# A change to a kernel

A Trainium2 kernel in Tile for eight cores. Each change is traced through the code before it is run; then its result is given, and at the end why.

## The inputs

From the reference program:

~~~python
kernel_name = 'mk_seq_preln_d1_jaxref_r4_6a69b6'
~~~

The reference program's inputs, by name, type and shape, before any split over the cores:

~~~text
L0_attn_x: bfloat16 [2, 1024, 512]
L0_attn_w_qkv: bfloat16 [512, 1536]
L0_attn_w_out: bfloat16 [512, 512]
L0_attn_decay_param: bfloat16 [16]
L0_ffn_gate_w: bfloat16 [512, 8]
L0_ffn_w_gate: bfloat16 [8, 512, 352]
L0_ffn_w_up: bfloat16 [8, 512, 352]
L0_ffn_w_down: bfloat16 [8, 352, 512]
L0_ffn_sw_gate: bfloat16 [512, 704]
L0_ffn_sw_up: bfloat16 [512, 704]
L0_ffn_sw_down: bfloat16 [704, 512]
~~~

## The kernel

This version passes the check below.

~~~python
import math
from contextlib import ExitStack
import numpy as np
import ml_dtypes
import concourse.bass as bass
from concourse import mybir
from concourse.replica_groups import get_cc_xor_peer_info
BF = mybir.dt.bfloat16
F32 = mybir.dt.float32
ACT = mybir.ActivationFunctionType
ALU = mybir.AluOpType
AX = mybir.AxisListType
GROUPS = [list(range(8))]
H = 16
E = 8
CAP = 96
HALF = 64
SL = [slice(0, HALF), slice(CAP - HALF, CAP)]
EPS = 1e-5
def input_shard_spec():
    return {"L0_attn_x": ("core_a", ("core_b", "hbm"), None)}
def _consts():
    p = np.arange(128)[:, None]
    f = np.arange(128)[None, :]
    tdiff = np.maximum(f - p, 0)
    before = (p < f)
    slot1 = np.broadcast_to(np.arange(1, HALF + 1)[None, :], (128, HALF))
    slotm = np.broadcast_to(-1 - np.arange(CAP - HALF, CAP)[None, :], (128, HALF))
    tail = np.concatenate([np.broadcast_to(255 - p, (128, 1)), np.broadcast_to(127 - p, (128, 1))], 1)
    t1 = np.broadcast_to(np.arange(1, 257)[None, :], (128, 256))
    h8 = (p % 8 == np.arange(8)[None, :])
    iota8 = np.broadcast_to(np.arange(8)[None, :], (128, 8))
    own = np.broadcast_to((np.arange(16)[:, None] % 8 == np.arange(8)[None, :]).reshape(1, 128), (128, 128))
    limit = np.broadcast_to(np.repeat([HALF, HALF, CAP], 8)[None, :], (128, 24))
    parts = [("tdiff", tdiff), ("tail", tail), ("own", own), ("h8", h8), ("t1", t1),
             ("before", before), ("slot1", slot1), ("slotm", slotm), ("iota8", iota8), ("limit", limit)]
    off, cols = {}, []
    n = 0
    for name, a in parts:
        a = np.asarray(a, np.float32)
        off[name] = (n, n + a.shape[1])
        n += a.shape[1]
        cols.append(a)
    return np.concatenate(cols, 1).astype(ml_dtypes.bfloat16), off
def _carry_consts():
    c = np.zeros((8, 72, 2), np.float32)
    c[:, 64:, 0] = -128.0
    for pid in range(8):
        for r in range(8):
            ok = r < pid and r // 4 == pid // 4
            c[pid, r * 8:(r + 1) * 8, 0] = 256.0 * (pid - 1 - r) if ok else 0.0
            c[pid, r * 8:(r + 1) * 8, 1] = 0.0 if ok else -30000.0
    return c
def kernel(tc, ins, outs):
    nc = tc.nc
    out = outs[0]
    x_d = ins["L0_attn_x"][0]
    cst, off = _consts()
    cst_d = nc.inline_tensor(cst, name="cst_tab")
    car_d = nc.inline_tensor(_carry_consts(), name="carry_tab")
    NC_ = cst.shape[1]
    pid = nc.sync.partition_id()
    with ExitStack() as ctx:
        ctx.enter_context(tc.manual_schedule())
        wp = ctx.enter_context(tc.tile_pool(name="w", bufs=1))
        ap = ctx.enter_context(tc.tile_pool(name="a", bufs=1))
        sp = ctx.enter_context(tc.tile_pool(name="s", bufs=2))
        ps = ctx.enter_context(tc.psum_pool(name="ps", bufs=1, reuse_waits="tile"))
        att_ctx = ctx.enter_context(ExitStack())
        at = att_ctx.enter_context(tc.tile_pool(name="at", bufs=1))
        def mm(shape, name, dt=F32):
            return ps.tile(shape, dt, name=name, tag="mm", bufs=4)
        x = ap.tile([128, 2, 512], BF, name="x")
        cs = ap.tile([128, NC_], BF, name="cs")
        dp = ap.tile([128, H], BF, name="dp")
        wq3 = [wp.tile([128, 4, 512], BF, name=f"wqkv{n}") for n in range(3)]
        car = ap.tile([72, 2], F32, name="car")
        wo = wp.tile([128, 4, 512], BF, name="wo")
        gw = wp.tile([128, 4, 8], BF, name="gw")
        swg = wp.tile([128, 4, 704], BF, name="swg")
        swu = wp.tile([128, 4, 704], BF, name="swu")
        swd = wp.tile([128, 6, 512], BF, name="swd")
        wgu = wp.tile([128, E, 2, 4, 352], BF, name="wgu")
        wdn = wp.tile([128, E, 3, 512], BF, name="wdn")
        wg = [wgu[:, e, 0] for e in range(E)]
        wu = [wgu[:, e, 1] for e in range(E)]
        wd = [wdn[:, e] for e in range(E)]
        def C(name, rows=128):
            a, b = off[name]
            return cs[0:rows, a:b]
        def pk(d):
            return d.rearrange("(p k) n -> p k n", k=4)
        def ts(i):
            return slice(i * 128, (i + 1) * 128)
        etab = ap.tile([128, 8], F32, name="etab")
        epst = ap.tile([128, 1], F32, name="epst")
        mhalf = ap.tile([128, 1], F32, name="mhalf")
        zero = at.tile([128, 512], BF, name="zero")
        ident = ap.tile([128, 128], BF, name="ident")
        c0 = off["t1"][0]
        c1 = off["before"][0]
        nc.sync.dma_start(out=x[:, 0, :], in_=x_d[0:128, :])
        nc.scalar.dma_start(out=x[:, 1, :], in_=x_d[128:256, :])
        nc.gpsimd.dma_start(out=dp[:], in_=ins["L0_attn_decay_param"][None, :].broadcast_to([128, H]))
        nc.gpsimd.dma_start(out=cs[:, 0:c0], in_=cst_d[:, 0:c0])
        nc.scalar.preload_act_table_set("natural_log_exp_and_others")
        wqkv_d = pk(ins["L0_attn_w_qkv"])
        nc.sync.dma_start(out=wq3[1][:], in_=wqkv_d[:, :, 512:1024])
        nc.sync.dma_start(out=wq3[2][:], in_=wqkv_d[:, :, 1024:1536])
        nc.sync.dma_start(out=wq3[0][:], in_=wqkv_d[:, :, 0:512])
        nc.sync.dma_start(out=cs[:, c0:c1], in_=cst_d[:, c0:c1])
        nc.sync.dma_start(out=car[:], in_=car_d[bass.ds(pid, 1), :, :].rearrange("a p c -> (a p) c"))
        nc.sync.dma_start(out=wo[:], in_=ins["L0_attn_w_out"].rearrange("(k p) n -> p k n", p=128))
        nc.sync.dma_start(out=swg[:], in_=pk(ins["L0_ffn_sw_gate"]))
        s_all = ap.tile([72, 2, 512], BF, name="s_all")
        ex_ctx = ctx.enter_context(ExitStack())
        cc = ex_ctx.enter_context(tc.collective(replica_groups=GROUPS, shared_outs=[s_all[0:64]], sems=1))
        cc.wait_entry_barrier(synchronizes=[])
        nc.vector.memset(zero[:], 0.0)
        nc.vector.memset(etab[:], math.e)
        nc.vector.memset(epst[:], EPS)
        nc.vector.memset(mhalf[:], -0.5)
        nc.gpsimd.memset(ident[:], 0.0)
        nc.gpsimd.affine_select(out=ident[:], in_=ident[:], pattern=[[1, 128]], compare_op=ALU.not_equal,
                                fill=1.0, base=0, channel_multiplier=-1)
        def warm(n, cols=512):
            junk = mm([128, 512], "junk")
            for _ in range(n):
                nc.tensor.matmul(out=junk[:, 0:cols], lhsT=zero[:, 0:128], rhs=zero[:, 0:cols], start=True, stop=True)
        def stats(srcs, name, between=None):
            st = sp.tile([128, len(srcs), 6], F32, name=f"st{name}")
            for n, s in enumerate(srcs):
                nc.vector.bn_stats(out=st[:, n, :], in_=s)
                if between:
                    between(n)
            mv = sp.tile([128, 2], F32, name=f"mv{name}")
            nc.vector.bn_aggr(out=mv[:], in_=st[:])
            return mv
        def rstd(mv, name, eng="act"):
            rs = sp.tile([128, 1], F32, name=f"rs{name}")
            if eng == "act":
                nc.scalar.activation(out=rs[:], in_=mv[:, 1:2], func=ACT.Ln, bias=epst[:])
                nc.scalar.activation(out=rs[:], in_=rs[:], func=ACT.Exp, scale=-0.5)
            else:
                nc.gpsimd.tensor_scalar(out=rs[:], in0=mv[:, 1:2], scalar1=EPS, scalar2=None, op0=ALU.add)
                nc.gpsimd.tensor_tensor(out=rs[:], in0=rs[:], in1=mhalf[:], op=ALU.pow)
            return rs
        def ln_apply(dst, src, mv, rs):
            nc.vector.tensor_scalar(out=dst, in0=src, scalar1=mv[:, 0:1], scalar2=rs[:], op0=ALU.subtract, op1=ALU.mult)
        def transpose4(src, parts=1):
            sv = src.rearrange("t (p k) -> t k p", k=4)
            tps = [mm([128, 4 // parts, 128], "tp", BF) for _ in range(parts)]
            for k in range(4):
                nc.tensor.transpose(out=tps[k * parts // 4][:, k % (4 // parts), :], in_=sv[:, k, :], identity=ident[:])
            return tps
        def split_copy(dst, tps):
            nc.scalar.activation(out=dst[:, 0:2, :], in_=tps[0][:], func=ACT.Copy)
            nc.vector.tensor_copy(out=dst[:, 2:4, :], in_=tps[1][:])
        xn = ap.tile([128, 2, 512], BF, name="xn")
        xnT = [ap.tile([128, 4, 128], BF, name=f"xnT{i}") for i in range(2)]
        kvk = [at.tile([128, H, 2, 32], BF, name=f"kvk{i}") for i in range(2)]
        kf = [kvk[i][:].rearrange("p (g h) a c -> p g (h a c)", g=2) for i in range(2)]
        xn2 = [ap.tile([128, 512], BF, name=f"xn2_{i}") for i in range(2)]
        xn2Ta = ap.tile([128, 4, 256], BF, name="xn2T")
        xn2T = [xn2Ta[:, :, ts(i)] for i in range(2)]
        def proj(i, n, pt=None, ks=range(4)):
            pt = pt or mm([128, 512], "pt")
            for k in ks:
                nc.tensor.matmul(out=pt[:], lhsT=xnT[i][:, k, :], rhs=wq3[n][:, k, :], start=(k == 0), stop=(k == 3))
            return pt
        def phi_exp(z):
            ez = sp.tile([128, 512], BF, name="ez")
            nc.scalar.activation(out=ez[:], in_=z[:], func=ACT.Exp)
            return ez
        def phi_dve(dst, z, ez):
            nc.vector.tensor_scalar(out=ez[:], in0=ez[:], scalar1=1.0, scalar2=None, op0=ALU.min)
            h32 = lambda t: t[:].rearrange("p (h c) -> p h c", c=32)
            nc.vector.scalar_tensor_tensor(out=dst, in0=h32(z), scalar=0.0, in1=h32(ez), op0=ALU.max, op1=ALU.add)
        warm(8)
        dpf = ap.tile([128, H], F32, name="dpf")
        ab = ap.tile([128, H], F32, name="ab")
        ab2 = ap.tile([128, H], F32, name="ab2")
        lnd = ap.tile([128, H], F32, name="lnd")
        mv0 = stats([x[:, 0, :]], "a")
        rs0 = rstd(mv0, "a")
        mv1 = stats([x[:, 1, :]], "a")
        rs1 = rstd(mv1, "a")
        ln_apply(xn[:, 0, :], x[:, 0, :], mv0, rs0)
        tp0 = transpose4(xn[:, 0, :], 2)
        nc.vector.tensor_scalar(out=ab[:], in0=dp[:], scalar1=-1.0, scalar2=None, op0=ALU.mult)
        nc.vector.tensor_scalar(out=dpf[:], in0=dp[:], scalar1=0.0, scalar2=None, op0=ALU.min)
        nc.vector.tensor_tensor(out=ab[:], in0=ab[:], in1=dp[:], op=ALU.max)
        ln_apply(xn[:, 1, :], x[:, 1, :], mv1, rs1)
        nc.scalar.activation(out=ab2[:], in_=ab[:], func=ACT.Exp, scale=-1.0)
        nc.scalar.activation(out=ab2[:], in_=ab2[:], func=ACT.Ln, bias=1.0)
        split_copy(xnT[0], tp0)
        nc.vector.tensor_tensor(out=lnd[:], in0=dpf[:], in1=ab2[:], op=ALU.subtract)
        tp1 = transpose4(xn[:, 1, :])[0]
        nc.scalar.activation(out=xnT[1][:], in_=tp1[:], func=ACT.Copy)
        kp0 = proj(0, 1)
        kp1 = proj(1, 1)
        Dt = at.tile([128, H, 128], BF, name="Dt")
        Df = at.tile([128, H, 128], F32, name="Df")
        De = at.tile([128, H, 128], BF, name="De")
        dendf = ap.tile([128, 2, H], F32, name="dendf")
        dend = ap.tile([128, 2, H], BF, name="dend")
        dendm = ap.tile([128, 2, H, 8], BF, name="dendm")
        def dfull(g, eng):
            hs = slice(g * 8, g * 8 + 8)
            eng.tensor_tensor(out=Df[:, hs, :], in0=C("tdiff")[:, None, :].broadcast_to([128, 8, 128]),
                              in1=lnd[:, hs][:, :, None].broadcast_to([128, 8, 128]), op=ALU.mult)
        def dmask(g):
            hs = slice(g * 8, g * 8 + 8)
            nc.gpsimd.affine_select(out=Dt[:, hs, :], in_=De[:, hs, :], pattern=[[0, 8], [1, 128]], compare_op=ALU.is_ge,
                                    fill=0.0, base=0, channel_multiplier=-1)
        for j in range(2):
            nc.gpsimd.tensor_tensor(out=dendf[:, j, :], in0=lnd[:], in1=C("tail")[:, j:j + 1].broadcast_to([128, H]), op=ALU.mult)
        dfull(0, nc.gpsimd)
        dfull(1, nc.vector)
        l64 = ap.tile([72, 2], F32, name="l64")
        lsel = ap.tile([72, 2, 8], F32, name="lsel")
        cb = ap.tile([72, 2], F32, name="cb")
        coef = ap.tile([72, 2, 256], BF, name="coef")
        nc.vector.tensor_tensor(out=lsel[:], in0=lnd[0:72, :].rearrange("p (g h) -> p g h", g=2),
                                in1=C("h8", 72)[:, None, :].broadcast_to([72, 2, 8]), op=ALU.mult)
        nc.scalar.activation(out=dend[:], in_=dendf[:], func=ACT.Exp)
        nc.vector.tensor_reduce(out=l64[:], in_=lsel[:], axis=AX.X, op=ALU.add)
        for j in range(2):
            nc.gpsimd.tensor_tensor(out=dendm[:, j], in0=dend[:, j, :][:, :, None].broadcast_to([128, H, 8]),
                                    in1=C("own").rearrange("p (h j) -> p h j", j=8), op=ALU.mult)
        nc.gpsimd.tensor_scalar(out=cb[:], in0=l64[:], scalar1=car[:, 0:1], scalar2=car[:, 1:2], op0=ALU.mult, op1=ALU.add)
        ek0 = phi_exp(kp0)
        phi_dve(kvk[0][:, :, 1, :], kp0, ek0)
        vp0 = proj(0, 2)
        ek1 = phi_exp(kp1)
        phi_dve(kvk[1][:, :, 1, :], kp1, ek1)
        vp1 = proj(1, 2)
        nc.scalar.activation(out=De[:, 8:16, :], in_=Df[:, 8:16, :], func=ACT.Exp)
        nc.scalar.activation(out=De[:, 0:8, :], in_=Df[:, 0:8, :], func=ACT.Exp)
        for i, vp in enumerate((vp0, vp1)):
            nc.vector.tensor_tensor(out=kvk[i][:, :, 0, :], in0=kvk[i][:, :, 1, :],
                                    in1=vp[:].rearrange("p (h c) -> p h c", c=32), op=ALU.mult)
        dmask(1)
        dmask(0)
        Pw = [ap.tile([128, E, CAP], BF, name=f"Pw{i}") for i in range(2)]
        ones = ap.tile([128, 128], BF, name="ones")
        for i, rest in ((0, slice(HALF, CAP)), (1, slice(0, CAP - HALF))):
            nc.gpsimd.memset(Pw[i][:, :, rest], 0.0)
        nc.gpsimd.memset(ones[:], 1.0)
        q = [at.tile([128, H, 32], BF, name=f"q{i}") for i in range(2)]
        s_me = ap.tile([8, 2, 512], BF, name="s_me")
        run = [ps.tile([128, 512], F32, name=f"run{j}", tag=f"run{j}", bufs=1) for j in range(4)]
        def end_state(js, res):
            for n, (dj, j) in enumerate(js):
                for g in range(2):
                    for h in range(8):
                        nc.tensor.matmul(out=res[g][:, h * 64:(h + 1) * 64], lhsT=dendm[:, dj, g * 8 + h, :],
                                         rhs=kf[j][:, g, h * 64:(h + 1) * 64], start=(n == 0 and h == 0),
                                         stop=(n == len(js) - 1), skip_group_check=True)
            return res
        def diag(i, g):
            for h in range(8):
                nc.tensor.matmul(out=run[i * 2 + g][:, h * 64:(h + 1) * 64], lhsT=Dt[:, g * 8 + h, :],
                                 rhs=kf[i][:, g, h * 64:(h + 1) * 64], start=(h == 0), stop=False, skip_group_check=True)
        qp0 = proj(0, 0, ks=range(3))
        se = end_state([(0, 0), (1, 1)], [mm([8, 512], "s_end") for _ in range(2)])
        def coefs(g):
            nc.scalar.activation(out=coef[:, g, :], in_=C("t1", 72), func=ACT.Exp, scale=l64[:, g:g + 1], bias=cb[:, g:g + 1])
        coefs(0)
        nc.vector.tensor_copy(out=s_me[:, 0, :], in_=se[0][:])
        gate = nc.scalar.activation(out=s_me[:, 1, :], in_=se[1][:], func=ACT.Copy)
        inc = cc.remote_dma_broadcast_einops(s_all[0:64], s_me[:], remote_sem=cc.sems[0], repeat="R p g f -> S (R p) g f")
        cc.wait_inc(cc.sems[0], inc, acquire=[s_all[0:64]])
        ex_ctx.close()
        proj(0, 0, qp0, [3])
        eq0 = phi_exp(qp0)
        coefs(1)
        first = nc.sync.dma_start(out=gw[:], in_=pk(ins["L0_ffn_gate_w"]))
        tc.add_manual_dep(first.ins, gate.ins.name, mybir.DependencyInfo(mybir.DependencyClass.Sync, mybir.DependencyReason.DATA),
                          reason="exchange goes first")
        nc.sync.dma_start(out=cs[:, c1:], in_=cst_d[:, c1:])
        nc.sync.dma_start(out=swu[:], in_=pk(ins["L0_ffn_sw_up"]))
        nc.sync.dma_start(out=swd[:, 0:4, :], in_=ins["L0_ffn_sw_down"][0:512, :].rearrange("(c p) n -> p c n", p=128))
        nc.sync.dma_start(out=swd[0:96, 4:6, :], in_=ins["L0_ffn_sw_down"][512:704, :].rearrange("(c p) n -> p c n", p=96))
        for e in range(E):
            nc.sync.dma_start(out=wg[e][:], in_=pk(ins["L0_ffn_w_gate"][e]))
            nc.sync.dma_start(out=wu[e][:], in_=pk(ins["L0_ffn_w_up"][e]))
        for e in range(E):
            nc.sync.dma_start(out=wd[e][:, 0:2, :], in_=ins["L0_ffn_w_down"][e, 0:256, :].rearrange("(c p) n -> p c n", p=128))
            nc.sync.dma_start(out=wd[e][:, 2, :], in_=ins["L0_ffn_w_down"][e, 224:352, :])
        phi_dve(q[0][:], qp0, eq0)
        qp1 = proj(1, 0)
        rq1 = at.tile([128, 512], BF, name="rq1")
        eq1 = phi_exp(qp1)
        nc.scalar.activation(out=rq1[:], in_=qp1[:], func=ACT.Relu)
        diag(0, 1)
        diag(0, 0)
        def carry(i):
            rows = 72 if i else 64
            for g in range(2):
                nc.tensor.matmul(out=run[i * 2 + g][:], lhsT=coef[0:rows, g, ts(i)], rhs=s_all[0:rows, g, :],
                                 start=False, stop=True, skip_group_check=True)
        carry(0)
        diag(1, 1)
        s0 = end_state([(1, 0)], [mm([8, 512], "s_end") for _ in range(2)])
        diag(1, 0)
        warm(3)
        rkv = [at.tile([128, H, 32], BF, name=f"rkv{i}") for i in range(2)]
        qk = [at.tile([128, H, 32], F32, name=f"qk{i}") for i in range(2)]
        un = [at.tile([128, H, 32], BF, name=f"un{i}") for i in range(2)]
        att = [at.tile([128, H, 32], BF, name=f"att{i}") for i in range(2)]
        den = [at.tile([128, H], F32, name=f"den{i}") for i in range(2)]
        aT = [at.tile([128, 4, 128], BF, name=f"aT{i}") for i in range(2)]
        def q_times(i, g):
            hs = slice(g * 8, g * 8 + 8)
            r4 = run[i * 2 + g][:].rearrange("p (h a c) -> p h a c", a=2, c=32)
            nc.vector.tensor_tensor(out=qk[i][:, hs, :], in0=q[i][:, hs, :], in1=r4[:, :, 1, :], op=ALU.mult)
            nc.scalar.activation(out=rkv[i][:, hs, :], in_=r4[:, :, 0, :], func=ACT.Copy)
        def q_kv(i, g, eng):
            hs = slice(g * 8, g * 8 + 8)
            eng.tensor_tensor(out=un[i][:, hs, :], in0=rkv[i][:, hs, :], in1=q[i][:, hs, :], op=ALU.mult)
        def den_sum(i):
            nc.vector.tensor_reduce(out=den[i][:], in_=qk[i][:], axis=AX.X, op=ALU.add)
        def den_max(i):
            nc.vector.tensor_scalar(out=den[i][:], in0=den[i][:], scalar1=1e-6, scalar2=None, op0=ALU.max)
        def den_inv(i):
            nc.vector.reciprocal(out=den[i][:], in_=den[i][:])
        def attend(i, g):
            hs = slice(g * 8, g * 8 + 8)
            nc.vector.tensor_tensor(out=att[i][:, hs, :], in0=un[i][:, hs, :], in1=den[i][:, hs][:, :, None].broadcast_to([128, 8, 32]), op=ALU.mult)
        acc = [None, None]
        def att_T(i, g):
            tp = mm([128, 2, 128], "tp", BF)
            sv = att[i][:].rearrange("p h c -> p (h c)")
            for k in range(2):
                nc.tensor.transpose(out=tp[:, k, :], in_=sv[:, (g * 2 + k) * 128:(g * 2 + k + 1) * 128], identity=ident[:])
            if i:
                nc.vector.tensor_copy(out=aT[i][:, g * 2:g * 2 + 2, :], in_=tp[:])
            else:
                nc.scalar.activation(out=aT[i][:, g * 2:g * 2 + 2, :], in_=tp[:], func=ACT.Copy)
        def residual(i):
            acc[i] = [ps.tile([128, 256], F32, name=f"acc{i}{n}", tag=f"run{i * 2 + n}", bufs=1) for n in range(2)]
            for n in range(2):
                nc.tensor.matmul(out=acc[i][n][:], lhsT=ident[:], rhs=x[:, i, n * 256:n * 256 + 256], start=True, stop=False, skip_group_check=True)
        def out_proj(i, g):
            for n in range(2):
                for k in (g * 2, g * 2 + 1):
                    nc.tensor.matmul(out=acc[i][n][:], lhsT=aT[i][:, k, :], rhs=wo[:, k, n * 256:n * 256 + 256], start=False, stop=(k == 3), skip_group_check=True)
        def ln2_apply(i, mv, rs):
            nb = sp.tile([128, 1], F32, name="nb")
            nc.vector.scalar_tensor_tensor(out=nb[:], in0=mv[:, 0:1], scalar=-1.0, in1=rs[:], op0=ALU.mult, op1=ALU.mult)
            nc.scalar.activation(out=xn2[i][:, 256:512], in_=acc[i][1][:], func=ACT.Identity, scale=rs[:], bias=nb[:])
            ln_apply(xn2[i][:, 0:256], acc[i][0][:], mv, rs)
        nc.vector.tensor_scalar(out=eq1[:], in0=eq1[:], scalar1=1.0, scalar2=None, op0=ALU.min)
        q_times(0, 0)
        q_kv(0, 0, nc.gpsimd)
        q_times(0, 1)
        q_kv(0, 1, nc.gpsimd)
        for g in range(2):
            nc.scalar.activation(out=s_all[64:72, g, :], in_=s0[g][:], func=ACT.Copy)
        carry(1)
        den_sum(0)
        den_max(0)
        den_inv(0)
        attend(0, 0)
        attend(0, 1)
        att_T(0, 0)
        residual(0)
        att_T(0, 1)
        out_proj(0, 0)
        out_proj(0, 1)
        warm(4)
        for g, eng in ((0, nc.vector), (1, nc.gpsimd)):
            cols = slice(g * 256, g * 256 + 256)
            eng.tensor_tensor(out=q[1][:, g * 8:g * 8 + 8, :].rearrange("p h c -> p (h c)"), in0=eq1[:, cols], in1=rq1[:, cols], op=ALU.add)
        q_times(1, 0)
        q_kv(1, 0, nc.gpsimd)
        q_times(1, 1)
        q_kv(1, 1, nc.gpsimd)
        den_sum(1)
        den_max(1)
        mv = stats([a[:] for a in acc[0]], "b", lambda n: n and den_inv(1))
        nm = sp.tile([128, 1], F32, name="nm")
        nc.vector.tensor_scalar(out=nm[:], in0=mv[:, 0:1], scalar1=-1.0, scalar2=None, op0=ALU.mult)
        r0 = rstd(mv, "b")
        nb0 = sp.tile([128, 1], F32, name="nb")
        nc.scalar.activation(out=nb0[:], in_=nm[:], func=ACT.Copy, scale=r0[:])
        for n in range(2):
            nc.scalar.activation(out=xn2[0][:, n * 256:n * 256 + 256], in_=acc[0][n][:], func=ACT.Identity, scale=r0[:], bias=nb0[:])
        attend(1, 0)
        attend(1, 1)
        att_T(1, 0)
        residual(1)
        att_T(1, 1)
        mx = ap.tile([128, 2, 8], F32, name="mx")
        ix = ap.tile([128, 2, 8], mybir.dt.uint32, name="ix")
        ixf = ap.tile([128, 2, 2], F32, name="ixf")
        pr = ap.tile([128, 2, 8], F32, name="pr")
        sm = ap.tile([128, 2], F32, name="sm")
        lg = ap.tile([128, 2, 8], F32, name="lg")
        sel = [ap.tile([128, 8], BF, name=f"sel{i}") for i in range(2)]
        pw = ap.tile([128, 2, 8], BF, name="pw")
        qs = [ap.tile([128, 8], BF, name=f"qs{i}") for i in range(2)]
        P = [ap.tile([128, E, CAP], BF, name=f"P{i}") for i in range(2)]
        def logits(i):
            lp = mm([128, 8], "lp")
            for k in range(4):
                nc.tensor.matmul(out=lp[:], lhsT=xn2T[i][:, k, :], rhs=gw[:, k, :], start=(k == 0), stop=(k == 3))
            nc.vector.tensor_copy(out=lg[:, i, :], in_=lp[:])
        def choose(i):
            nc.vector.max(out=mx[:, i, :], in_=lg[:, i, :])
            nc.vector.max_index(out=ix[:, i, :], in_max=mx[:, i, :], in_values=lg[:, i, :])
            nc.vector.tensor_copy(out=ixf[:, i, :], in_=ix[:, i, 0:2])
            s0 = sp.tile([128, 8], BF, name="s0")
            nc.vector.tensor_scalar(out=s0[:], in0=C("iota8"), scalar1=ixf[:, i, 0:1], scalar2=None, op0=ALU.is_equal)
            nc.vector.scalar_tensor_tensor(out=sel[i][:], in0=C("iota8"), scalar=ixf[:, i, 1:2], in1=s0[:], op0=ALU.is_equal, op1=ALU.add)
        def weights(i):
            nc.gpsimd.tensor_tensor(out=pr[:, i, :], in0=lg[:, i, :], in1=mx[:, i, 0:1].broadcast_to([128, 8]), op=ALU.subtract)
            nc.gpsimd.tensor_tensor(out=pr[:, i, :], in0=etab[:], in1=pr[:, i, :], op=ALU.pow)
            nc.vector.tensor_reduce(out=sm[:, i:i + 1], in_=pr[:, i, :], axis=AX.X, op=ALU.add)
            nc.vector.reciprocal(out=sm[:, i:i + 1], in_=sm[:, i:i + 1])
            nc.vector.tensor_scalar(out=pw[:, i, :], in0=pr[:, i, :], scalar1=sm[:, i:i + 1], scalar2=None, op0=ALU.mult)
        def slots(i):
            pp = mm([128, 8], "pp")
            nc.tensor.matmul(out=pp[:], lhsT=C("before"), rhs=sel[i][:], start=True, stop=True)
            if i == 0:
                nc.vector.scalar_tensor_tensor(out=qs[i][:], in0=pp[:], scalar=1.0, in1=sel[i][:], op0=ALU.add, op1=ALU.mult)
            else:
                nc.vector.scalar_tensor_tensor(out=qs[i][:], in0=pp[:], scalar=float(-CAP), in1=sel[i][:], op0=ALU.add, op1=ALU.mult)
        def onehot(i):
            nc.vector.tensor_tensor(out=P[i][:, :, SL[i]], in0=C("slot1" if i == 0 else "slotm")[:, None, :].broadcast_to([128, E, HALF]),
                                    in1=qs[i][:][:, :, None].broadcast_to([128, E, HALF]), op=ALU.is_equal)
        def weighted(i):
            nc.gpsimd.tensor_tensor(out=Pw[i][:, :, SL[i]], in0=P[i][:, :, SL[i]],
                                    in1=pw[:, i, :][:, :, None].broadcast_to([128, E, HALF]), op=ALU.mult)
        over = ap.tile([1, 24], F32, name="over")
        overi = ap.tile([1, 1], mybir.dt.int32, name="overi")
        def count():
            cp = mm([128, 24], "cp")
            for j, tiles in enumerate(((0,), (1,), (0, 1))):
                for i in tiles:
                    nc.tensor.matmul(out=cp[:, j * 8:j * 8 + 8], lhsT=ones[:], rhs=sel[i][:], start=(i == tiles[0]), stop=(i == tiles[-1]))
            nc.vector.tensor_tensor(out=over[:], in0=cp[0:1, :], in1=C("limit", 1), op=ALU.subtract)
            nc.vector.tensor_reduce(out=overi[:], in_=over[:], axis=AX.X, op=ALU.max)
        sh0 = [0, 128, 256, 384, 512, 608]
        shk = [128, 128, 128, 128, 96, 96]
        gs = ap.tile([128, 6, 256], BF, name="gs")
        def shared_up_one(w_, i, hb):
            o_ = mm([128, 3, 128], "sgu")
            for c in range(3):
                h0, m = sh0[hb * 3 + c], shk[hb * 3 + c]
                for k in range(4):
                    nc.tensor.matmul(out=o_[0:m, c, :], lhsT=w_[:, k, h0:h0 + m], rhs=xn2T[i][:, k, :],
                                     start=(k == 0), stop=(k == 3))
            return o_
        def shared_up(i, hb):
            return shared_up_one(swg, i, hb), shared_up_one(swu, i, hb), i, hb
        def shared_silu(gp, up, i, hb):
            sg = sp.tile([128, 3, 128], BF, name="sg")
            for c, m in ((slice(0, 3), 128),) if hb == 0 else ((slice(0, 1), 128), (slice(1, 3), 96)):
                nc.scalar.activation(out=sg[0:m, c, :], in_=gp[0:m, c, :], func=ACT.Silu)
            return sg, up, i, hb
        def shared_mul(sg, up, i, hb):
            for c, m in ((slice(0, 3), 128),) if hb == 0 else ((slice(0, 1), 128), (slice(1, 3), 96)):
                nc.vector.tensor_tensor(out=gs[0:m, hb * 3 + c.start:hb * 3 + c.stop, ts(i)], in0=sg[0:m, c, :], in1=up[0:m, c, :], op=ALU.mult)
        def shared_glu(*su):
            shared_mul(*shared_silu(*su))
        def shared_down(i, n):
            for c in range(6):
                kk = shk[c]
                nc.tensor.matmul(out=acc[i][n][:], lhsT=gs[0:kk, c, ts(i)], rhs=swd[0:kk, c, n * 256:n * 256 + 256], start=False, stop=False, skip_group_check=True)
        out_proj(1, 0)
        out_proj(1, 1)
        tpn = transpose4(xn2[0][:], 2)
        nc.scalar.activation(out=xn2T[0][:, 0:2, :], in_=tpn[0][:], func=ACT.Copy)
        nc.scalar.preload_act_table_set("silu_and_others")
        mv = stats([a[:] for a in acc[1]], "b", lambda n: n or nc.vector.tensor_copy(out=xn2T[0][:, 2:4, :], in_=tpn[1][:]))
        st_ = mv, rstd(mv, "b", "pool")
        logits(0)
        choose(0)
        su00 = shared_up(0, 0)
        su00 = shared_silu(*su00)
        ln2_apply(1, *st_)
        shared_mul(*su00)
        sg01 = shared_up_one(swg, 0, 1)
        slots(0)
        tpn = transpose4(xn2[1][:])[0]
        nc.vector.tensor_copy(out=xn2T[1], in_=tpn[:])
        onehot(0)
        su01 = shared_up_one(swu, 0, 1)
        logits(1)
        choose(1)
        su10 = shared_up(1, 0)
        slots(1)
        shared_glu(sg01, su01, 0, 1)
        onehot(1)
        weights(0)
        weights(1)
        shared_glu(*su10)
        weighted(0)
        weighted(1)
        su11 = shared_up(1, 1)
        shared_glu(*su11)
        shared_down(0, 0)
        shared_down(0, 1)
        att_ctx.close()
        xg = ap.tile([128, 4, E * CAP], BF, name="xg")
        flip = 0
        for hf in range(2):
            for k in range(4):
                gp = mm([128, 4, CAP], "gat")
                for i in range(2):
                    nc.tensor.matmul(out=gp[:, :, SL[i]], lhsT=xn2[i][:].rearrange("t (p k) -> t k p", k=4)[:, k, :],
                                     rhs=P[i][:, hf * 4:hf * 4 + 4, SL[i]], start=(i == 0), stop=(i == 1), skip_group_check=True)
                dst = xg[:, k, hf * 384:(hf + 1) * 384].rearrange("p (e s) -> p e s", e=4)
                if k % 2:
                    nc.vector.tensor_copy(out=dst, in_=gp[:])
                else:
                    nc.scalar.activation(out=dst, in_=gp[:], func=ACT.Copy)
        NCH = E * CAP // 128
        PT = ap.tile([128, NCH, 256], BF, name="PT")
        hh = [0, 128, 224]
        hk = [128, 96, 128]
        gt = ap.tile([128, E, 3, CAP], BF, name="gt")
        def scatter_mat(b):
            tp = mm([128, 3, 256], "ptp", BF)
            for c in range(3):
                for i in range(2):
                    nc.tensor.transpose(out=tp[:, c, ts(i)], in_=Pw[i][:].rearrange("p e s -> p (e s)")[:, ts(b * 3 + c)], identity=ident[:])
            if b:
                nc.vector.tensor_copy(out=PT[:, 3:6, :], in_=tp[:])
            else:
                nc.scalar.activation(out=PT[:, 0:3, :], in_=tp[:], func=ACT.Copy)
        def expert_up(e):
            gp = mm([128, 3, CAP], "egp")
            up = mm([128, 3, CAP], "eup")
            for w_, o_ in ((wg[e], gp), (wu[e], up)):
                for c in range(3):
                    for k in range(4):
                        nc.tensor.matmul(out=o_[:, c, :], lhsT=w_[:, k, hh[c]:hh[c] + 128], rhs=xg[:, k, e * CAP:(e + 1) * CAP],
                                         start=(k == 0), stop=(k == 3))
            return gp, up
        def expert_glu(e, gp, up):
            sg = sp.tile([128, 3, CAP], BF, name="eg")
            nc.scalar.activation(out=sg[:], in_=gp[:], func=ACT.Silu)
            nc.vector.tensor_tensor(out=gt[:, e], in0=sg[:], in1=up[:], op=ALU.mult)
        for e in range(E - 1):
            expert_glu(e, *expert_up(e))
            if e == 2:
                count()
            if e in (4, 5):
                scatter_mat(e - 4)
        last = expert_up(E - 1)
        spill = nc.values_load(overi[:])
        with tc.If(spill > 0, preferred_fallthrough_block=False):
            cw = [ap.tile([128, 8], BF, name=f"cw{i}") for i in range(2)]
            for i in range(2):
                nc.vector.tensor_tensor(out=cw[i][:], in0=sel[i][:], in1=pw[:, i, :], op=ALU.mult)
            nc.vector.memset(PT[:], 0.0)
            wb = ap.tile([128, 256], BF, name="wb")
            wbp = mm([128, 256], "wbp")
            gu = mm([128, 2, 256], "gu")
            gd = ap.tile([128, 3, 256], BF, name="gd")
            with tc.For_i(0, E) as e:
                for i in range(2):
                    nc.tensor.matmul(out=wbp[:, ts(i)], lhsT=cw[i][:, bass.ds(e, 1)].broadcast_to([128, 128]), rhs=ident[:], start=True, stop=True)
                nc.vector.tensor_copy(out=wb[:], in_=wbp[:])
                for c in range(3):
                    for j in range(2):
                        for k in range(4):
                            nc.tensor.matmul(out=gu[:, j, :], lhsT=wgu[:, bass.ds(e, 1), j, k, hh[c]:hh[c] + 128].squeeze(1), rhs=xn2Ta[:, k, :],
                                             start=(k == 0), stop=(k == 3))
                    nc.scalar.activation(out=gd[:, c, :], in_=gu[:, 0, :], func=ACT.Silu)
                    nc.vector.tensor_tensor(out=gd[:, c, :], in0=gd[:, c, :], in1=gu[:, 1, :], op=ALU.mult)
                    nc.vector.tensor_tensor(out=gd[:, c, :], in0=gd[:, c, :], in1=wb[:], op=ALU.mult)
                for i in range(2):
                    for n in range(2):
                        for c in range(3):
                            nc.tensor.matmul(out=acc[i][n][:], lhsT=gd[0:hk[c], c, ts(i)],
                                             rhs=wdn[0:hk[c], bass.ds(e, 1), c, n * 256:n * 256 + 256].squeeze(1),
                                             start=False, stop=False, skip_group_check=True)
        expert_glu(E - 1, *last)
        fin = ctx.enter_context(tc.tile_pool(name="fin", bufs=1))
        o_me = [fin.tile([128, 512], BF, name="o_me0"), fin.tile([128, 256], BF, name="o_me1"), fin.tile([128, 256], BF, name="o_me2")]
        o_near = [fin.tile([128, 3, n], BF, name=f"o_near{j}") for j, n in enumerate((512, 256, 256))]
        o_far = [fin.tile([128, 4, n], BF, name=f"o_far{j}") for j, n in enumerate((512, 256, 256))]
        y = fin.tile([128, NCH, 512], BF, name="y")
        def pieces(e):
            runs = []
            for u in range(CAP // 32):
                g = e * (CAP // 32) + u
                a, c, b = u * 32, g // 4, g % 4 * 32
                if runs:
                    a0, n0, c0, b0 = runs[-1]
                    room = min({0: 128, 32: 32, 64: 64, 96: 32}[v] for v in (a0, b0))
                    if c == c0 and b == b0 + n0 and n0 + 32 <= room:
                        runs[-1] = (a0, n0 + 32, c0, b0)
                        continue
                runs.append((a, 32, c, b))
            return runs
        def down(e, n):
            yp = mm([CAP, 256], "yp")
            cols = slice(n * 256, n * 256 + 256)
            for c in range(3):
                nc.tensor.matmul(out=yp[:], lhsT=gt[0:hk[c], e, c, :], rhs=wd[e][0:hk[c], c, cols], start=(c == 0), stop=(c == 2))
            for a, m, ch, b in pieces(e):
                if e % 2:
                    nc.scalar.activation(out=y[b:b + m, ch, cols], in_=yp[a:a + m, :], func=ACT.Copy)
                else:
                    nc.vector.tensor_copy(out=y[b:b + m, ch, cols], in_=yp[a:a + m, :])
        def combine(i, ch, n):
            nc.tensor.matmul(out=acc[i][n][:], lhsT=PT[:, ch, ts(i)], rhs=y[:, ch, n * 256:n * 256 + 256], start=False,
                             stop=(ch == NCH - 1), skip_group_check=True)
        done = {((c + 1) * 128 - 1) // CAP: c for c in range(NCH)}
        for e in range(E):
            down(e, 0)
            if e - 2 in done:
                combine(0, done[e - 2], 0)
                combine(1, done[e - 2], 0)
        shared_down(1, 0)
        for ch in (NCH - 2, NCH - 1):
            combine(0, ch, 0)
            combine(1, ch, 0)
        nc.scalar.activation(out=o_me[0][:, 0:256], in_=acc[0][0][:], func=ACT.Copy)
        nc.vector.tensor_copy(out=o_me[0][:, 256:512], in_=acc[1][0][:])
        for e in range(E):
            down(e, 1)
            if e - 2 in done:
                combine(0, done[e - 2], 1)
        shared_down(1, 1)
        combine(0, NCH - 2, 1)
        combine(0, NCH - 1, 1)
        nc.scalar.activation(out=o_me[1][:], in_=acc[0][1][:], func=ACT.Copy)
        for ch in range(NCH):
            combine(1, ch, 1)
        nc.vector.tensor_copy(out=o_me[2][:], in_=acc[1][1][:])
        ov = out.rearrange("b t d -> (b t) d").rearrange("(r i p) d -> p r i d", r=8, i=2)
        dst = [ov[:, :, :, 0:256], ov[:, :, 0, 256:512], ov[:, :, 1, 256:512]]
        def store(eng, n, r, m, src):
            to = dst[n][:, r:r + m]
            if n == 0:
                eng.dma_start(out=to.rearrange("p r i d -> p (r i) d"), in_=src.rearrange("p r (i d) -> p (r i) d", i=2))
            else:
                eng.dma_start(out=to, in_=src)
        with tc.collective(replica_groups=GROUPS, shared_outs=[o[:] for o in o_near + o_far], sems=6) as cc:
            for arm in tc.SwitchCoreId([mybir.EngineType.Pool, mybir.EngineType.SP, mybir.EngineType.Activation]):
                r = arm.logical % 8
                peers = [get_cc_xor_peer_info(arm.logical - r + s, s, node_id_4=arm.node_id_4) for s in range(8)]
                if r == 0:
                    cc.wait_entry_barrier(synchronizes=[])
                for n in range(3):
                    if r == 0:
                        eng = nc.scalar if n else nc.sync
                        store(eng, n, 0, 1, o_me[n][:, None, :])
                        cc.wait_inc(cc.sems[n], sum(p.peer_dma_mask.bit_count() for p in peers[1:4]), acquire=[o_near[n][:]])
                        store(eng, n, 1, 3, o_near[n][:])
                        cc.wait_inc(cc.sems[3 + n], sum(p.peer_dma_mask.bit_count() for p in peers[4:]), acquire=[o_far[n][:]])
                        store(nc.sync, n, 4, 4, o_far[n][:])
                        continue
                    to = o_near[n][:, r - 1] if r < 4 else o_far[n][:, r - 4]
                    cc.remote_dma(to, o_me[n][:], remote_sem=cc.sems[n if r < 4 else 3 + n], pid=peers[r].peer_pid,
                                  routing_id=peers[r].peer_routing_id, dma_engine_mask=peers[r].peer_dma_mask)
~~~

## The check

Each version is built for the chip and then run in the instruction-level simulator with its race detector on. The run must end, and the outputs must be finite and agree with the reference within bounds. A version can fail by a data race, a semaphore race, a deadlock, NaN or inf, wrong values, a read of memory that it has not written, or a refusal by the build. The simulator fills memory that was never written with NaN and refuses most reads of bytes that still belong to an earlier tile. Tile gives a tile its slot at its first write; tiles of one tag take their slots in the order in which the code first writes them, while other ready work may be reordered; a deadlock over slots is found when the kernel is built.

## Change 1, to the kernel above

~~~diff
--- before.py
+++ after.py
@@ -77,8 +77,7 @@
         car = ap.tile([72, 2], F32, name="car")
         wo = wp.tile([128, 4, 512], BF, name="wo")
         gw = wp.tile([128, 4, 8], BF, name="gw")
-        swg = wp.tile([128, 4, 704], BF, name="swg")
-        swu = wp.tile([128, 4, 704], BF, name="swu")
+        swgu = wp.tile([128, 2, 4, 704], BF, name="swgu")
         swd = wp.tile([128, 6, 512], BF, name="swd")
         wgu = wp.tile([128, E, 2, 4, 352], BF, name="wgu")
         wdn = wp.tile([128, E, 3, 512], BF, name="wdn")
@@ -111,7 +110,7 @@
         nc.sync.dma_start(out=cs[:, c0:c1], in_=cst_d[:, c0:c1])
         nc.sync.dma_start(out=car[:], in_=car_d[bass.ds(pid, 1), :, :].rearrange("a p c -> (a p) c"))
         nc.sync.dma_start(out=wo[:], in_=ins["L0_attn_w_out"].rearrange("(k p) n -> p k n", p=128))
-        nc.sync.dma_start(out=swg[:], in_=pk(ins["L0_ffn_sw_gate"]))
+        nc.sync.dma_start(out=swgu[:, 0], in_=pk(ins["L0_ffn_sw_gate"]))
         s_all = ap.tile([72, 2, 512], BF, name="s_all")
         ex_ctx = ctx.enter_context(ExitStack())
         cc = ex_ctx.enter_context(tc.collective(replica_groups=GROUPS, shared_outs=[s_all[0:64]], sems=1))
@@ -279,9 +278,9 @@
         tc.add_manual_dep(first.ins, gate.ins.name, mybir.DependencyInfo(mybir.DependencyClass.Sync, mybir.DependencyReason.DATA),
                           reason="exchange goes first")
         nc.sync.dma_start(out=cs[:, c1:], in_=cst_d[:, c1:])
-        nc.sync.dma_start(out=swu[:], in_=pk(ins["L0_ffn_sw_up"]))
-        nc.sync.dma_start(out=swd[:, 0:4, :], in_=ins["L0_ffn_sw_down"][0:512, :].rearrange("(c p) n -> p c n", p=128))
-        nc.sync.dma_start(out=swd[0:96, 4:6, :], in_=ins["L0_ffn_sw_down"][512:704, :].rearrange("(c p) n -> p c n", p=96))
+        nc.sync.dma_start(out=swgu[:, 1], in_=pk(ins["L0_ffn_sw_up"]))
+        nc.sync.dma_start(out=swd[:, 0:5, :], in_=ins["L0_ffn_sw_down"][0:640, :].rearrange("(c p) n -> p c n", p=128))
+        nc.sync.dma_start(out=swd[:, 5, :], in_=ins["L0_ffn_sw_down"][576:704, :])
         for e in range(E):
             nc.sync.dma_start(out=wg[e][:], in_=pk(ins["L0_ffn_w_gate"][e]))
             nc.sync.dma_start(out=wu[e][:], in_=pk(ins["L0_ffn_w_up"][e]))
@@ -442,33 +441,39 @@
                     nc.tensor.matmul(out=cp[:, j * 8:j * 8 + 8], lhsT=ones[:], rhs=sel[i][:], start=(i == tiles[0]), stop=(i == tiles[-1]))
             nc.vector.tensor_tensor(out=over[:], in0=cp[0:1, :], in1=C("limit", 1), op=ALU.subtract)
             nc.vector.tensor_reduce(out=overi[:], in_=over[:], axis=AX.X, op=ALU.max)
-        sh0 = [0, 128, 256, 384, 512, 608]
-        shk = [128, 128, 128, 128, 96, 96]
         gs = ap.tile([128, 6, 256], BF, name="gs")
-        def shared_up_one(w_, i, hb):
-            o_ = mm([128, 3, 128], "sgu")
-            for c in range(3):
-                h0, m = sh0[hb * 3 + c], shk[hb * 3 + c]
-                for k in range(4):
-                    nc.tensor.matmul(out=o_[0:m, c, :], lhsT=w_[:, k, h0:h0 + m], rhs=xn2T[i][:, k, :],
-                                     start=(k == 0), stop=(k == 3))
-            return o_
+        nc.gpsimd.memset(gs[0:64, 5, :], 0.0)
+        def shared_block(o_, i, w_, c):
+            for k in range(4):
+                lhsT = swgu[:, w_, k, c * 128:c * 128 + 128] if c < 5 else swgu[:, :, k, 640:704]
+                nc.tensor.matmul(out=o_, lhsT=lhsT, rhs=xn2T[i][:, k, :], start=(k == 0), stop=(k == 3))
+        def shared_gate(i, hb):
+            gp = mm([128, 3, 128], "sgu")
+            for j in range(3):
+                shared_block(gp[:, j, :], i, 0, hb * 3 + j)
+            return gp
+        def shared_lin(i, hb):
+            up = mm([128, 3 - hb, 128], "sgu")
+            for j in range(3 - hb):
+                shared_block(up[:, j, :], i, 1, hb * 3 + j)
+            return up
         def shared_up(i, hb):
-            return shared_up_one(swg, i, hb), shared_up_one(swu, i, hb), i, hb
+            return shared_gate(i, hb), shared_lin(i, hb), i, hb
         def shared_silu(gp, up, i, hb):
             sg = sp.tile([128, 3, 128], BF, name="sg")
-            for c, m in ((slice(0, 3), 128),) if hb == 0 else ((slice(0, 1), 128), (slice(1, 3), 96)):
-                nc.scalar.activation(out=sg[0:m, c, :], in_=gp[0:m, c, :], func=ACT.Silu)
-            return sg, up, i, hb
-        def shared_mul(sg, up, i, hb):
-            for c, m in ((slice(0, 3), 128),) if hb == 0 else ((slice(0, 1), 128), (slice(1, 3), 96)):
-                nc.vector.tensor_tensor(out=gs[0:m, hb * 3 + c.start:hb * 3 + c.stop, ts(i)], in0=sg[0:m, c, :], in1=up[0:m, c, :], op=ALU.mult)
+            nc.scalar.activation(out=sg[:, 0:3 - hb, :], in_=gp[:, 0:3 - hb, :], func=ACT.Silu)
+            if hb:
+                nc.scalar.activation(out=sg[64:128, 2, :], in_=gp[0:64, 2, :], func=ACT.Silu)
+            return sg, gp, up, i, hb
+        def shared_mul(sg, gp, up, i, hb):
+            nc.vector.tensor_tensor(out=gs[:, hb * 3:5 if hb else 3, ts(i)], in0=sg[:, 0:3 - hb, :], in1=up[:], op=ALU.mult)
+            if hb:
+                nc.vector.tensor_tensor(out=gs[64:128, 5, ts(i)], in0=sg[64:128, 2, :], in1=gp[64:128, 2, :], op=ALU.mult)
         def shared_glu(*su):
             shared_mul(*shared_silu(*su))
         def shared_down(i, n):
             for c in range(6):
-                kk = shk[c]
-                nc.tensor.matmul(out=acc[i][n][:], lhsT=gs[0:kk, c, ts(i)], rhs=swd[0:kk, c, n * 256:n * 256 + 256], start=False, stop=False, skip_group_check=True)
+                nc.tensor.matmul(out=acc[i][n][:], lhsT=gs[:, c, ts(i)], rhs=swd[:, c, n * 256:n * 256 + 256], start=False, stop=False, skip_group_check=True)
         out_proj(1, 0)
         out_proj(1, 1)
         tpn = transpose4(xn2[0][:], 2)
@@ -482,12 +487,12 @@
         su00 = shared_silu(*su00)
         ln2_apply(1, *st_)
         shared_mul(*su00)
-        sg01 = shared_up_one(swg, 0, 1)
+        sg01 = shared_gate(0, 1)
         slots(0)
         tpn = transpose4(xn2[1][:])[0]
         nc.vector.tensor_copy(out=xn2T[1], in_=tpn[:])
         onehot(0)
-        su01 = shared_up_one(swu, 0, 1)
+        su01 = shared_lin(0, 1)
         logits(1)
         choose(1)
         su10 = shared_up(1, 0)
~~~

### Trace

1. Hunks in order.
 - Tiles: `swg` and `swu` (each `[128, 4, 704]`) become `swgu [128, 2, 4, 704]`.
 - The gate DMA writes `swgu[:, 0]`; later the up DMA writes `swgu[:, 1]`.
 - `swd`: chunks 0 to 4 take rows 0:640, and chunk 5 takes rows 576:704, all 128 partitions.
 - `sh0`/`shk` go. `gs[0:64, 5, :]` gets a Pool memset. `shared_gate`, `shared_lin`, `shared_silu`, `shared_mul` and `shared_down` are rewritten; tag `mm` (4 slots) and tag `sg` (2 slots) are used.
 - The calls `sg01` and `su01` are renamed.

2. Space. `swg` plus `swu` is 2 x 4 x 704 x 2 = 11264 bytes per partition; `swgu` is 2 x 2816 x 2 = 11264. `gs` and `swd` keep their shapes. No growth.

3. Names. Does anything still read `swg`, `swu`, `sh0` or `shk`? The experts use `hh` and `hk`; the spill block uses `wgu` and `wdn`. All readers of the old names lie in replaced lines.

4. Weights and chunks. Blocks c = 0, 1, 4 take columns 0:128, 128:256, 512:640 of gate (`w_` 0) or up (`w_` 1). Block c = 5 takes `swgu[:, :, k, 640:704]`: two runs of 64 columns, 2816 elements apart. The output has 128 rows: rows 0:64 are gate columns 640:704, rows 64:128 are up columns 640:704. `shared_gate(i, 1)` runs c = 3, 4, 5; `shared_lin(i, 1)` runs c = 3, 4 into `[128, 2, 128]`. Every hidden column 0:704 is formed once in each projection.

5. Is that stationary operand legal? Its partitions are dim 0, and the later dims are element steps inside the row, ending at 2816 + 3 x 704 + 704 = 5632 elements, the tile's own end. The Trainium skill's SBUF page allows several step/count pairs within a partition, with a 16-bit step; 2816 fits. The column count is 128. The builder's own check on a two-run `lhsT` is not printed, so a little doubt stays there.

6. Silu with hb = 1. `sg[:, 0:2, :]` comes from `gp[:, 0:2, :]`. Then `sg[64:128, 2, :]` comes from `gp[0:64, 2, :]`, a shift of 64 partitions on ScalarE. The unchanged `y[b:b + m, ch, cols]` copies from `yp[a:a + m, :]` already shift partitions, and `pieces` gives room 64 at starts 0 and 64. Both sides here hold 64 partitions at 0 and 64.

7. Multiply with hb = 1. `gs[:, 3:5, ts(i)]` = `sg[:, 0:2]` x `up[:]`, shapes `[128, 2, 128]` on all three. `gs[64:128, 5, ts(i)]` = `sg[64:128, 2]` x `gp[64:128, 2]`: all start at 64, with one PSUM input. With hb = 0 the slice is 0:3 against a three-block `up`. Rows 0:64 of `sg[:, 2]` stay unwritten at hb = 1 and are not read.

8. Bank conflict on `gp`? VectorE now reads the same bank that ScalarE reads. The DVE product reads `sg[64:128, 2, :]`, the output of the last silu on that `gp`, so the tracked dependency puts it after both ScalarE reads; the earlier DVE product reads `up`, another tile and bank. The three accumulation groups in one `gp` bank run one after another to completion, so a later `start` clearing bits loses nothing.

9. Chunk 5 in `shared_down`: `gs[:, 5, ts(i)]` against `swd[:, 5, :]`. Partitions 0:64 hold rows 576:640 and meet zeros from `nc.gpsimd.memset(gs[0:64, 5, :], 0.0)`; partitions 64:128 hold rows 640:704 and meet the last 64 products. Rows 576:640 count once, through chunk 4. The memset covers all 256 columns, so both i are defined, and the weights there are loaded, so zero meets finite values. Its Pool neighbours are `q_kv(1, 1, nc.gpsimd)` before and `weights` after, which touch other tiles.

10. Slots of `mm`. A hb = 1 `gp` is now freed by VectorE instead of ScalarE. Does that close a cycle? First writes run: lp0, g00, u00, g01, pp0, tpn, u01, lp1, g10, u10, pp1, g11, u11. At lp1 the held tiles are g01 and u01; pp0 and tpn are freed by DVE work placed earlier, so lp1, g10 and u10 go through the other two slots. At pp1 all four are held: g01, u01, g10, u10.

11. Before the change g01 could be freed by a ScalarE silu. Now g01 needs the DVE product that the code writes after `slots(1)`, and the DVE instruction of `slots(1)` itself waits for pp1. If pp1 had to take g01's slot with DVE in code order, it would be a cycle.

12. There is another exit: g10 has hb = 0, and only `shared_silu` reads it. ScalarE runs silu of g01 (its `sg` is the second slot), then silu of g10 into the slot of sg00, whose reader `shared_mul(*su00)` is much earlier on DVE. Neither needs pp1, so g10's slot frees and pp1 takes it.

13. A strict ring would make pp1 follow u01 (four tiles back), which DVE frees after `slots(1)` in the passing code too. So under a ring with strict DVE order that code could not build; either any freed slot serves or ready DVE work moves ahead. In both cases the new version proceeds: after pp1 is read, DVE frees g01 and u01, and g11 and u11 follow.

14. For su11, silu and product follow at once; sg11 reuses the slot of sg01, whose last reader is the DVE product in `shared_glu(sg01, su01, 0, 1)`, earlier on DVE. Closed.

15. DMA dependencies: the new reader of `swgu[:, 1]` inside `shared_gate(0, 1)` waits on the up DMA, issued on the sync queue with no wait on this PE work. `gw` still carries the manual dependency, and the exchange semaphores are untouched.

16. Weighing: no certain fault was found. The riskiest new access is the second read of `gp` by VectorE, which lengthens its slot; it closes because `shared_silu` for hb = 0 frees g10 through ScalarE alone. What remains is the two-run stationary operand at the builder. The forecast is a pass.

Verdict before the run: it passes the check (chance of passing: 82 in 100).

### Result

The version was refused by the build.

~~~text
AssertionError: matmul: the stationary operand (lhsT) lowers to [[5632, 128], [2816, 2], [1, 64]], which must be a [K, M] pattern with exactly one free dimension (got 3 dims including the partition dim); slice or rearrange lhsT so its free dims merge (the compiler back end: "RHS AP can only have one free dimension")
~~~

## Trying a fix

The message refuses a stationary operand `[[5632, 128], [2816, 2], [1, 64]]`. Its 5632 is the row of `swgu` (2 x 4 x 704), 2816 the distance from a gate column to the same up column, and 64 the tail 640:704. That is `swgu[:, :, k, 640:704]` in `shared_block`, taken at c = 5. Step 5 judged two runs inside a partition legal, but in a plain matmul (no `perf_mode=DoubleRow`) `lhsT` may have exactly one free dimension, and these runs cannot merge. A repair that keeps the packed block has to put the 64 gate and 64 up tail columns side by side for each k. Interleaving the projections per k in a `[128, 4, 1408]` tile, with the up tail at 704:768 and up columns 0:640 after it, gives one run 640:768. Two 64-column matmuls would also be legal, but would abandon the packed block. The other `lhsT` slices are single runs.

~~~diff
--- before.py
+++ after.py
@@ -78,5 +78,5 @@
         wo = wp.tile([128, 4, 512], BF, name="wo")
         gw = wp.tile([128, 4, 8], BF, name="gw")
-        swgu = wp.tile([128, 2, 4, 704], BF, name="swgu")
+        swgu = wp.tile([128, 4, 1408], BF, name="swgu")
         swd = wp.tile([128, 6, 512], BF, name="swd")
         wgu = wp.tile([128, E, 2, 4, 352], BF, name="wgu")
@@ -111,5 +111,5 @@
         nc.sync.dma_start(out=car[:], in_=car_d[bass.ds(pid, 1), :, :].rearrange("a p c -> (a p) c"))
         nc.sync.dma_start(out=wo[:], in_=ins["L0_attn_w_out"].rearrange("(k p) n -> p k n", p=128))
-        nc.sync.dma_start(out=swgu[:, 0], in_=pk(ins["L0_ffn_sw_gate"]))
+        nc.sync.dma_start(out=swgu[:, :, 0:704], in_=pk(ins["L0_ffn_sw_gate"]))
         s_all = ap.tile([72, 2, 512], BF, name="s_all")
         ex_ctx = ctx.enter_context(ExitStack())
@@ -279,5 +279,6 @@
                           reason="exchange goes first")
         nc.sync.dma_start(out=cs[:, c1:], in_=cst_d[:, c1:])
-        nc.sync.dma_start(out=swgu[:, 1], in_=pk(ins["L0_ffn_sw_up"]))
+        nc.sync.dma_start(out=swgu[:, :, 704:768], in_=pk(ins["L0_ffn_sw_up"])[:, :, 640:704])
+        nc.sync.dma_start(out=swgu[:, :, 768:1408], in_=pk(ins["L0_ffn_sw_up"])[:, :, 0:640])
         nc.sync.dma_start(out=swd[:, 0:5, :], in_=ins["L0_ffn_sw_down"][0:640, :].rearrange("(c p) n -> p c n", p=128))
         nc.sync.dma_start(out=swd[:, 5, :], in_=ins["L0_ffn_sw_down"][576:704, :])
@@ -446,6 +447,6 @@
         def shared_block(o_, i, w_, c):
             for k in range(4):
-                lhsT = swgu[:, w_, k, c * 128:c * 128 + 128] if c < 5 else swgu[:, :, k, 640:704]
-                nc.tensor.matmul(out=o_, lhsT=lhsT, rhs=xn2T[i][:, k, :], start=(k == 0), stop=(k == 3))
+                h0 = w_ * 768 + c * 128
+                nc.tensor.matmul(out=o_, lhsT=swgu[:, k, h0:h0 + 128], rhs=xn2T[i][:, k, :], start=(k == 0), stop=(k == 3))
         def shared_gate(i, hb):
             gp = mm([128, 3, 128], "sgu")
~~~

Every `lhsT` is now 128 adjacent columns. Gate blocks start at 0 to 640, up blocks at 768 to 1280, ending at 1408; block 5 gives gate rows then up rows as `shared_mul` expects. The tile stays at 11264 bytes per partition. One more DMA is issued, and three write strided rows. The main risk is a slot cycle of tag `mm` that the refusal hid; silu of g10 on ScalarE should free a slot for pp1. Chance of passing: 83 in 100.

The patched version passed the check.

The run confirms that the build accepts the repacked operand and that the check passes; the patched version was not run on a chip. The patch cures the fault for the check and keeps the packed block, giving up the single up load. "The other `lhsT` slices are single runs" and "Every `lhsT` is now 128 adjacent columns" hold for `shared_block` but are false of the whole kernel: `xn2[i]` in the gather steps by 4 and `dendm` has 8 columns.

## Why change 1 failed

The rule comes from the message: in a plain matmul (no `perf_mode=DoubleRow`), a stationary operand lowers to a partition dimension and exactly one free dimension. The Trainium skill's SBUF page, which step 5 cites, describes step and count pairs of operands in general; a build can still hold one operand to a narrower form.

Before the change these lines were safe because `shared_up_one` took each `lhsT` from one tile, `swg` or `swu`, with k fixed, so that only a column range was left.

On a chip. The build refuses this version, so no program exists and nothing reaches a chip.

The trace in hindsight. Step 5 met the exact operand and leaned the wrong way. It took the general statement about "several step/count pairs within a partition" as cover for a stationary operand, checked only the partition dimension, the bounds, the step size and the column count of 128, and left no more than "a little doubt" for the builder's own check. Step 16 then carried the remainder as "the two-run stationary operand at the builder" while naming the second read of `gp` by VectorE as the riskiest new access, and its forecast of a pass was false.

The printed code gave a warning, though not the rule: every other `lhsT` in it has one free dimension, such as `dendm[:, dj, g * 8 + h, :]`, `wgu[...].squeeze(1)` and the `cw` broadcast, whereas several-dimension patterns appear as `rhs`, as in `P[i][:, hf * 4:hf * 4 + 4, SL[i]]`. The new slice was the first exception.

Step 9 misnames a neighbour: after the `gs` memset the next Pool work is `rstd(mv, "b", "pool")`, not `weights`; it writes `rs` and reads `mv` and `mhalf`, so the conclusion there holds. The slot argument of steps 10 to 13 had no bearing on this result; the patched version keeps that slot order and passes.

To carry over. When a change joins two weight slices in one matmul by slicing an outer dimension of `lhsT`, write out its lowered step/count pairs: without `perf_mode=DoubleRow` they must merge into one free dimension. A general rule about operand patterns does not establish that for the stationary operand.
